# Pacing of the GpSimd queue during the column gather of the sorted-record phase

A Trainium2 kernel in raw Bass, reviewed for correctness before it was run.

## The reference

~~~python
import numpy as np
import jax
import jax.numpy as jnp
def _softmax(x, axis=-1):
    return jax.nn.softmax(x, axis=axis)
def _gelu(x):
    return jax.nn.gelu(x, approximate=True)
def _silu(x):
    return jax.nn.silu(x)
def _sigmoid(x):
    return jax.nn.sigmoid(x)
def _layernorm(x, axis=-1, eps=1e-05):
    m = jnp.mean(x, axis=axis, keepdims=True)
    v = jnp.var(x, axis=axis, keepdims=True)
    return (x - m) / jnp.sqrt(v + eps)
def _scatter_add(tgt, idx, src, axis=0):
    return tgt.at[idx].add(src)
def _segment_sum(src, seg, n):
    return jax.ops.segment_sum(src, seg, n)
kernel_name = 'mk_gps_d1_gnn_r8_93bc4c'
def setup_inputs(seed: int=0):
    np.random.seed(seed)
    _w = jnp.asarray
    def _rec_inputs():
        import jax
        import jax.numpy as jnp
        _gk = jax.random.key(seed)
        x = -0.0003713 + 1 * jax.random.normal(jax.random.fold_in(_gk, 1), (6250, 256), jnp.float32)
        _s = jax.random.randint(jax.random.fold_in(_gk, 2), (50000,), 0, 6250, jnp.int32)
        _d = jax.random.randint(jax.random.fold_in(_gk, 3), (50000,), 0, 6250, jnp.int32)
        _loop = jnp.arange(6250, dtype=jnp.int32)
        src = jnp.concatenate([_s, _d, _loop])
        dst = jnp.concatenate([_d, _s, _loop])
        _o = jnp.argsort(dst, stable=True)
        src = src[_o]
        dst = dst[_o]
        edge_weight = jax.random.uniform(jax.random.fold_in(_gk, 12), (106250,), jnp.float32, 0.0, 0.0624999)
        edge_weight_n2 = jax.random.uniform(jax.random.fold_in(_gk, 13), (106250,), jnp.float32, 0.0, 0.0624999)
        return (x, src, dst, edge_weight, edge_weight_n2)
    x, src, dst, edge_weight, edge_weight_n2 = _rec_inputs()
    def _L0_gnn_setup():
        import jax, jax.numpy as jnp
        import numpy as np
        N = 6250
        E = 100000
        D_IN = 256
        D_OUT = 256
        def _spmm(row, col, val, h, n_nodes):
            return jax.ops.segment_sum(val[:, None] * h[col], row, num_segments=n_nodes)
        if __name__ == '__main__':
            out = reference(**setup_inputs())
            print(out.shape, out.dtype)
        key = jax.random.key(seed)
        ks = jax.random.split(key, 12)
        stdv = 1.0 / np.sqrt(D_OUT)
        u = lambda k, shape, s: jax.random.uniform(k, shape, jnp.float32, -s, s)
        return {'x': jax.random.normal(ks[0], (N, D_IN), jnp.float32), 'val_low': jax.random.uniform(ks[1], (E,), jnp.float32) * (1.0 / 16.0), 'val_high': jax.random.uniform(ks[2], (E,), jnp.float32) * (1.0 / 16.0), 'weight_low': u(ks[3], (D_IN, D_OUT), stdv), 'weight_high': u(ks[4], (D_IN, D_OUT), stdv), 'weight_mlp': u(ks[5], (D_IN, D_OUT), stdv), 'att_vec_low': u(ks[6], (D_OUT, 1), 1.0), 'att_vec_high': u(ks[7], (D_OUT, 1), 1.0), 'att_vec_mlp': u(ks[8], (D_OUT, 1), 1.0), 'att_vec': u(ks[9], (3, 3), 1.0 / np.sqrt(3.0)), 'row': jax.random.randint(ks[10], (E,), 0, N), 'col': jax.random.randint(ks[11], (E,), 0, N)}
    _L0_gnn_all = _L0_gnn_setup()
    _L0_gnn_in = {k: v for k, v in _L0_gnn_all.items() if k in ('weight_low', 'weight_high', 'weight_mlp', 'att_vec_low', 'att_vec_high', 'att_vec_mlp', 'att_vec')}
    del _L0_gnn_all
    def _L0_mix_setup():
        import jax, jax.numpy as jnp
        import numpy as np
        MIDC = 256
        HEADS = 8
        HEADC = MIDC // HEADS
        EPS = 1e-05
        def _ln(x, gamma, beta):
            mu = jnp.mean(x, axis=-1, keepdims=True)
            var = jnp.var(x, axis=-1, keepdims=True)
            return (x - mu) * jax.lax.rsqrt(var + EPS) * gamma + beta
        key = jax.random.key(seed)
        ks = jax.random.split(key, 8)
        B, HW, C = (8, 512, MIDC)
        s = 1.0 / np.sqrt(C)
        return {'x': jax.random.normal(ks[0], (B, HW, C), jnp.float32), 'w_qkv': jax.random.normal(ks[1], (C, 3 * C), jnp.float32) * s, 'b_qkv': jnp.zeros((3 * C,), jnp.float32), 'kln_g': jnp.ones((HEADC,), jnp.float32), 'kln_b': jnp.zeros((HEADC,), jnp.float32), 'vln_g': jnp.ones((HEADC,), jnp.float32), 'vln_b': jnp.zeros((HEADC,), jnp.float32), 'w1': jax.random.normal(ks[2], (C, C), jnp.float32) * s, 'b1': jnp.zeros((C,), jnp.float32), 'w2': jax.random.normal(ks[3], (C, C), jnp.float32) * s, 'b2': jnp.zeros((C,), jnp.float32)}
    _L0_mix_all = _L0_mix_setup()
    _L0_mix_in = {k: v for k, v in _L0_mix_all.items() if k in ('w_qkv', 'b_qkv', 'kln_g', 'kln_b', 'vln_g', 'vln_b', 'w1', 'b1', 'w2', 'b2')}
    del _L0_mix_all
    def _L0_ffn_setup():
        import jax, jax.numpy as jnp
        import numpy as np
        B, S, D = (8, 512, 256)
        H = 4 * D
        CAPACITY = 0.5
        key = jax.random.key(seed)
        ks = jax.random.split(key, 6)
        x = jax.random.normal(ks[0], (B, S, D), dtype=jnp.float32)
        attention_mask = jnp.zeros((B, 1, 1, S), dtype=jnp.float32)
        wr = jax.random.normal(ks[1], (D, 1), dtype=jnp.float32) * 0.02
        br = jnp.zeros((1,), dtype=jnp.float32)
        w1 = jax.random.normal(ks[2], (D, H), dtype=jnp.float32) * 0.02
        b1 = jnp.zeros((H,), dtype=jnp.float32)
        w2 = jax.random.normal(ks[3], (H, D), dtype=jnp.float32) * 0.02
        b2 = jnp.zeros((D,), dtype=jnp.float32)
        return {'x': x, 'attention_mask': attention_mask, 'wr': wr, 'br': br, 'w1': w1, 'b1': b1, 'w2': w2, 'b2': b2}
    _L0_ffn_all = _L0_ffn_setup()
    _L0_ffn_in = {k: v for k, v in _L0_ffn_all.items() if k in ('attention_mask', 'wr', 'br', 'w1', 'b1', 'w2', 'b2')}
    del _L0_ffn_all
    return {'x': x, 'src': src, 'dst': dst, 'edge_weight': edge_weight, 'edge_weight_n2': edge_weight_n2, 'L0_gnn_weight_low': _L0_gnn_in['weight_low'], 'L0_gnn_weight_high': _L0_gnn_in['weight_high'], 'L0_gnn_weight_mlp': _L0_gnn_in['weight_mlp'], 'L0_gnn_att_vec_low': _L0_gnn_in['att_vec_low'], 'L0_gnn_att_vec_high': _L0_gnn_in['att_vec_high'], 'L0_gnn_att_vec_mlp': _L0_gnn_in['att_vec_mlp'], 'L0_gnn_att_vec': _L0_gnn_in['att_vec'], 'L0_mix_w_qkv': _L0_mix_in['w_qkv'], 'L0_mix_b_qkv': _L0_mix_in['b_qkv'], 'L0_mix_kln_g': _L0_mix_in['kln_g'], 'L0_mix_kln_b': _L0_mix_in['kln_b'], 'L0_mix_vln_g': _L0_mix_in['vln_g'], 'L0_mix_vln_b': _L0_mix_in['vln_b'], 'L0_mix_w1': _L0_mix_in['w1'], 'L0_mix_b1': _L0_mix_in['b1'], 'L0_mix_w2': _L0_mix_in['w2'], 'L0_mix_b2': _L0_mix_in['b2'], 'L0_ffn_attention_mask': _L0_ffn_in['attention_mask'], 'L0_ffn_wr': _L0_ffn_in['wr'], 'L0_ffn_br': _L0_ffn_in['br'], 'L0_ffn_w1': _L0_ffn_in['w1'], 'L0_ffn_b1': _L0_ffn_in['b1'], 'L0_ffn_w2': _L0_ffn_in['w2'], 'L0_ffn_b2': _L0_ffn_in['b2']}
def reference(x, src, dst, edge_weight, edge_weight_n2, L0_gnn_weight_low, L0_gnn_weight_high, L0_gnn_weight_mlp, L0_gnn_att_vec_low, L0_gnn_att_vec_high, L0_gnn_att_vec_mlp, L0_gnn_att_vec, L0_mix_w_qkv, L0_mix_b_qkv, L0_mix_kln_g, L0_mix_kln_b, L0_mix_vln_g, L0_mix_vln_b, L0_mix_w1, L0_mix_b1, L0_mix_w2, L0_mix_b2, L0_ffn_attention_mask, L0_ffn_wr, L0_ffn_br, L0_ffn_w1, L0_ffn_b1, L0_ffn_w2, L0_ffn_b2):
    import jax
    import jax.numpy as jnp
    def _L0_gnn_ref(x, val_low, val_high, weight_low, weight_high, weight_mlp, att_vec_low, att_vec_high, att_vec_mlp, att_vec, row, col):
        import jax, jax.numpy as jnp
        import numpy as np
        N = 6250
        E = 100000
        D_IN = 256
        D_OUT = 256
        def _spmm(row, col, val, h, n_nodes):
            return jax.ops.segment_sum(val[:, None] * h[col], row, num_segments=n_nodes)
        if __name__ == '__main__':
            out = reference(**setup_inputs())
            print(out.shape, out.dtype)
        n = x.shape[0]
        output_low = jax.nn.relu(_spmm(row, col, val_low, x @ weight_low, n))
        output_high = jax.nn.relu(_spmm(row, col, val_high, x @ weight_high, n))
        output_mlp = jax.nn.relu(x @ weight_mlp)
        T = 3.0
        logits = jnp.concatenate([output_low @ att_vec_low, output_high @ att_vec_high, output_mlp @ att_vec_mlp], axis=1)
        att = jax.nn.softmax(jax.nn.sigmoid(logits) @ att_vec / T, axis=1)
        return 3.0 * (att[:, 0:1] * output_low + att[:, 1:2] * output_high + att[:, 2:3] * output_mlp)
    def _L0_mix_ref(x, w_qkv, b_qkv, kln_g, kln_b, vln_g, vln_b, w1, b1, w2, b2):
        import jax, jax.numpy as jnp
        import numpy as np
        MIDC = 256
        HEADS = 8
        HEADC = MIDC // HEADS
        EPS = 1e-05
        def _ln(x, gamma, beta):
            mu = jnp.mean(x, axis=-1, keepdims=True)
            var = jnp.var(x, axis=-1, keepdims=True)
            return (x - mu) * jax.lax.rsqrt(var + EPS) * gamma + beta
        B, HW, C = x.shape
        bias = x
        qkv = (x @ w_qkv + b_qkv).reshape(B, HW, HEADS, 3 * HEADC)
        qkv = qkv.transpose(0, 2, 1, 3)
        q, k, v = jnp.split(qkv, 3, axis=-1)
        k = _ln(k, kln_g, kln_b)
        v = _ln(v, vln_g, vln_b)
        kv = jnp.einsum('bhnd,bhne->bhde', k, v) / HW
        out = jnp.einsum('bhnd,bhde->bhne', q, kv)
        out = out.transpose(0, 2, 1, 3).reshape(B, HW, C)
        ret = out + bias
        h = jax.nn.gelu(ret @ w1 + b1, approximate=False)
        return h @ w2 + b2 + bias
    def _L0_ffn_ref(x, attention_mask, wr, br, w1, b1, w2, b2):
        import jax, jax.numpy as jnp
        import numpy as np
        B, S, D = (8, 512, 256)
        H = 4 * D
        CAPACITY = 0.5
        b, s, d = x.shape
        weights = (jnp.einsum('bsd,do->bso', x, wr) + br)[..., 0]
        k = max(1, int(CAPACITY * s))
        kk = k - 1 if k > 1 else 1
        _, idx = jax.lax.top_k(weights, k)
        sel_idx = idx[:, :kk]
        sel = jnp.take_along_axis(x, sel_idx[:, :, None], axis=1)
        h = jax.nn.gelu(jnp.einsum('bkd,dh->bkh', sel, w1) + b1)
        y = jnp.einsum('bkh,hd->bkd', h, w2) + b2
        w_sel = jnp.take_along_axis(weights, sel_idx, axis=1)
        y = y * w_sel[..., None]
        batch_idx = jnp.arange(b)[:, None]
        processed = jnp.zeros_like(x).at[batch_idx, sel_idx].set(y)
        return processed + x
    xn = _layernorm(x, axis=-1)
    x = x + _L0_gnn_ref(xn, edge_weight, edge_weight_n2, L0_gnn_weight_low, L0_gnn_weight_high, L0_gnn_weight_mlp, L0_gnn_att_vec_low, L0_gnn_att_vec_high, L0_gnn_att_vec_mlp, L0_gnn_att_vec, src, dst) + _L0_mix_ref(xn[None], L0_mix_w_qkv, L0_mix_b_qkv, L0_mix_kln_g, L0_mix_kln_b, L0_mix_vln_g, L0_mix_vln_b, L0_mix_w1, L0_mix_b1, L0_mix_w2, L0_mix_b2)[0]
    x = x + _L0_ffn_ref(_layernorm(x, axis=-1)[None], L0_ffn_attention_mask, L0_ffn_wr, L0_ffn_br, L0_ffn_w1, L0_ffn_b1, L0_ffn_w2, L0_ffn_b2)[0]
    return x
_drawn_inputs = setup_inputs
def setup_inputs(seed=0):
    import zlib
    import numpy as np
    out = dict(_drawn_inputs(seed))
    spreads = {'L0_mix_b_qkv': (0.0, 0.1),
     'L0_mix_kln_g': (1.0, 0.6),
     'L0_mix_kln_b': (0.0, 0.45),
     'L0_mix_vln_g': (1.0, 0.596),
     'L0_mix_vln_b': (0.0, 0.404),
     'L0_mix_b1': (0.0, 0.1),
     'L0_mix_b2': (0.0, 0.1),
     'L0_ffn_b1': (0.0, 0.8),
     'L0_ffn_b2': (0.0, 0.8)}
    factors = {'edge_weight': 4.446,
     'edge_weight_n2': 4.297,
     'L0_gnn_att_vec_low': 8.0,
     'L0_gnn_att_vec_high': 8.0,
     'L0_gnn_att_vec_mlp': 8.0,
     'L0_gnn_att_vec': 6.058,
     'L0_ffn_wr': 5.682,
     'L0_ffn_w1': 6.332,
     'L0_ffn_w2': 5.936}
    for name, (base, spread) in spreads.items():
        noise = np.random.default_rng([zlib.crc32(name.encode()), seed]).standard_normal(out[name].shape)
        drawn = base * np.exp(spread * noise) if base else spread * noise
        out[name] = jnp.asarray(drawn.astype(out[name].dtype))
    for name, factor in factors.items():
        out[name] = (out[name] * factor).astype(out[name].dtype)
    return out
~~~

## The kernel before

This version passed the check below.

Parts that the change does not touch are left out, as marked.

~~~python
from contextlib import ExitStack
import concourse.bass as bass
from concourse import mybir
F32 = mybir.dt.float32
F16 = mybir.dt.float16
I32 = mybir.dt.int32
U16 = mybir.dt.uint16
BF16 = mybir.dt.bfloat16
ALU = mybir.AluOpType
ACT = mybir.ActivationFunctionType
AX = mybir.AxisListType
P = 128
BK = 64
HALF = 16
H1, H2 = 13, 8
HG = 7
BB = 28
GS = 14
REC = 3
GROUPS = BB // GS
GC = 30
OFF = 1800
GR = 32
VIS = 5
NBUF = 4
EPS = 1e-5
MAGIC = 1.5 * 2.0 ** 23
SENTINEL = -3.0e38
# ... lines 29 to 34 left out
def build(nc, a, out):
    N, D = a["x"].shape
    E = a["src"].shape[0]
    HID = a["L0_ffn_w1"].shape[1]
    T = -(-N // P)
    TAIL = N - (T - 1) * P
    NB = 2 * T
    KD = D // P
    KF = HID // P
    HEADS, HC = 8, 32
    HB = P // HC
    VW = P + HB
    SUMS = KD * VW
    KVW = SUMS + KD * HB
    G = -(-E // (P * BB))
    SLOTS = G * BB
    FULL = E // P
    REST = E - FULL * P
    PR = P
    UNITS = GC // REC
    STEPS = PR * UNITS
    CAP = REC * STEPS
    CHUNKS = G * STEPS
    NT = NB + 1
    NR = H1 * H2
    COLS = 4 * -(-(E + (REC - 1) * NB * G) // (4 * P))
    CBITS = COLS.bit_length()
    BOTH = 2 * VIS
    READ = COLS + BOTH
    NBLK = -(-READ // P)
    QUADS = COLS // 4
    SCAT = 16 * UNITS
    KEEP = max(1, int(0.5 * N)) - 1
    Q = T // 2
    NW = 26
    FOUR = 4
    NQ = -(-T // FOUR)
    MIX = NQ + 1
    SPILL = 0
    OUT = ((0, 4), (4, 10), (10, 18), (18, 26), (26, 34), (34, 42), (42, 49))
    assert D == 256 and HID == 1024 and T == 49 and NB < NT <= NR and G % 2 == 0 and G == 30
    assert BB * P + (REC - 1) * NB <= PR * GC and T == FOUR * (NQ - 1) + 1 and G >= 2 * MIX and BB * P + (REC - 1) * NB - OFF <= 2048 and OFF % GC == 0 and BB % HG == 0 and FULL < SLOTS
    assert CHUNKS * REC < 2 ** 17 and 2 * CBITS <= 24 and GR == 32 and BOTH == 10 and 8 * P >= COLS and READ * P <= CHUNKS * REC and CHUNKS * REC % P == 0 and NBLK == 7 and COLS % 4 == 0 and (NB * BK) // (BK * H2) < H1
    xn_dram = nc.dram_tensor("xn_rows", (N, D), F32).ap()
    xx_dram = nc.dram_tensor("x_plus_xn_rows", (N, D), F32).ap()
    rec_dram = nc.dram_tensor("sorted_records", (CHUNKS, 4 * REC), F32).ap()
    with ExitStack() as ctx:
        sems = {}
        def S(name):
            if name not in sems:
                sems[name] = ctx.enter_context(nc.semaphore(name))
            return sems[name]
        def sb(name, shape, dt=F32):
            return ctx.enter_context(nc.sbuf_tensor(name, shape, dt))
        AW = 26000
# ... lines 90 to 119 left out
        MIXED = r1.at
# ... lines 121 to 130 left out
        SORTED = r1.at
# ... lines 132 to 206 left out
                n *= m
            width = n if dt in (F32, I32) else -(-n // 2)
            at = lead[where]
            lead[where] = at + width
            assert lead[where] <= spare
            flat = (base if where == "base" else side)[0:shape[0], at:at + width]
            if dt != F32:
                flat = flat.bitcast(dt)
            if len(shape) == 2:
                return flat
            names = "abcd"[:len(shape) - 1]
            return flat.rearrange(f"p ({' '.join(names)}) -> p {' '.join(names)}", **dict(zip(names, shape[1:])))
        digit = lead_take("base", [P, 3, SLOTS], I32)
        h12 = lead_take("base", [P, 2, SLOTS], BF16)
        oh2 = lead_take("base", [P, SLOTS * H2], BF16)
        oh1 = lead_take("side", [P, SLOTS * H1], BF16)
        grid = lead_take("base", [P, H1, HG], I32)
        grid_eq = lead_take("base", [P, H1, HG])
        jmask = lead_take("base", [P, HG])
        hmask = lead_take("base", [P, H1])
        spread = lead_take("base", [P, H2, H1, H2])
        hsel = lead_take("base", [P, G * H2, HG])
        hcnt = lead_take("base", [P, G, H2])
        cnt_t = lead_take("base", [P, G])
        cnt_c = lead_take("base", [P, G])
        runs = lead_take("base", [P, G])
        runs_all = lead_take("base", [P, G])
        lposs = lead_take("base", [P, G])
        fill = lead_take("base", [P, G])
        incl = lead_take("base", [P, G])
        excl = lead_take("base", [P, G])
        gstart = lead_take("base", [P, 1])
        neg98 = lead_take("base", [P, 1])
        delta = lead_take("base", [P, G])
        ddi = lead_take("base", [P, G], I32)
        dlo = lead_take("base", [P, G], I32)
        pclip = lead_take("side", [1, NR])
        pint = lead_take("side", [1, NR], I32)
        ptab = lead_take("side", [1, NR], I32)
        pcol = lead_take("side", [1, NB + 1])
        starts = lead_take("side", [1, 2, NB])
        span = lead_take("side", [1, NB])
        over = lead_take("side", [1, NB])
        over_sum = lead_take("side", [1, NB])
        words = lead_take("side", [1, NB])
        far = r1.take([P, 2, NB])
        past = r1.take([P, 2, NB])
        last = r1.take([P, 6])
        twice = r1.take([P, BB, 2], BF16)
        cell_twice = r1.take([P, BB, 2], BF16)
        halfdiff = lead_take("side", [P, P])
        off_i = lead_take("side", [P, GC], I32)
        wqkv = lead_take("side", [P, KD, 3 * D])
        bqkv = lead_take("side", [P, 3 * D])
        wkv = lead_take("side", [P, KD, 2 * D])
        wq = lead_take("side", [P, KD, D])
        bkv = lead_take("side", [P, 2 * D])
        bkv3 = lead_take("side", [P, 2 * D], BF16)
        row_no = lead_take("side", [P, P], I32)
        lead["base"] = 0
        free = ht[:, :, :, :, :].rearrange("p a k u n -> p (a k u n)")
        rest = free[:, 0:2 * D]
        part = free[:, 2 * D:3 * D].bitcast(BF16)
        b2f = free[:, 3 * D:4 * D]
        b2m = w1p[:, 0, :]
        kn = lead_take("base", [P, FOUR, D])
        vs = lead_take("base", [P, FOUR, KD, VW])
        sq = lead_take("base", [P, FOUR, 2 * D])
        fold = lead_take("base", [P, 2, KD, P])
        wqt = lead_take("base", [P, KD, D])
        atm = lead_take("base", [P, KD, D])
        ident = sb("ident", [P, P])
        ones_f = sb("ones_f", [P, P])
        ones_b = sb("ones_b", [P, P], BF16)
        before = sb("before", [P, P], BF16)
        zero_b = sb("zero_b", [P, KVW], BF16)
        iota_b = sb("iota_b", [P, NR], BF16)
        iota15 = sb("iota15", [P, 15])
        ramp = sb("ramp", [P, NR], I32)
        io64 = sb("io64", [P, BK])
        packed = sb("packed", [1, NB], I32)
        more_at = sb("more_at", [1, NB], I32)
        free_word = sb("free_word", [P, 1], I32)
        bq = sb("bq", [P, KD])
        gam_v = sb("gam_v", [P, HC])
        bet_v = sb("bet_v", [P, HC])
        gam_k = sb("gam_k", [P, 1])
        bet_k = sb("bet_k", [P, 1])
        b1m = sb("b1m", [P, KD])
        att9 = sb("att9", [P, 9])
        br = sb("br", [P, 1])
        b1f = sb("b1f", [P, KF])
        b2f3 = sb("b2f3", [P, D], BF16)
        st6 = sb("st6", [P, 6])
        mv = sb("mv", [P, 2])
        kv_sum = sb("kv_sum", [P, 2 * KD])
        kv_row = sb("kv_row", [P, 2 * KD])
        bp = sb("bp", [P, KD])
        b1p = sb("b1p", [P, KD])
        lg = sb("lg", [P, 3])
        l3 = sb("l3", [P, T])
        sg = sb("sg", [P, 8, 3])
        nr = sb("nr", [P, 8])
        nri = sb("nri", [P, 2], I32)
        const_1_5 = sb("const_1_5", [P, 1])
        att_neg = sb("att_neg", [P, 3, 3])
        att_prod = sb("att_prod", [P, 3, 3])
        wall = sb("wall", [P, T])
        ybuf = sb("ybuf", [P, D])
        kc = sb("kc", [P, 16])
        eqb = sb("eqb", [P, T], BF16)
        bank = [ctx.enter_context(nc.psum_tensor(f"bank{i}", [P, 512], F32)) for i in range(8)]
        psT = bank[2].rearrange("p (k u n) -> p k u n", k=KD, u=2)
        KVB = (3, 4, 6, 7)
        RANKS = GROUPS * NB
        DEST = 320
        block = ctx.enter_context(nc.Block())
        def schedule(eng, slot):
            for n in range(MIX):
                slot(n, n % 2, n if n < NQ else None, n + 1 if n + 1 < NQ else None, n - 1 if 0 < n <= NQ else None, None, None)
            early = NQ - SPILL
            for n in range(MIX, G):
                a = n - MIX
                slot(n, n % 2, None, None, None, a if a < early else None, a - 1 if 0 < a <= early else None)
            for k in range(SPILL + 1):
                a = early + k
                slot(G + k, k % 2, None, None, None, a if a < NQ else None, a - 1 if k else None)
        def is_batch(g):
            return not isinstance(g, int) or 0 <= g < G
        def in_slot(g):
            return is_batch(g) and not (isinstance(g, int) and g == 0)
        def parity(a, par):
            return a % 2 if isinstance(a, int) else par
        def tiles_of(a):
            return 1 if isinstance(a, int) and a == NQ - 1 else FOUR
        def pairs_of(a):
            return ((0, 1),) if tiles_of(a) == 1 else ((0, 2), (1, 2))
        def bucket_word(eng, b):
            return eng.value_load(packed[0:1, b:b + 1], min_val=0, max_val=2 ** (2 * CBITS) - 1)
        def first_col(eng, word):
            return eng.snap(word % 2 ** CBITS, min_val=0, max_val=COLS - 1)
        def extra_cols(eng, word):
            return eng.snap((word // 2 ** CBITS) % 2 ** CBITS, min_val=0, max_val=COLS - 1)
        def extras_so_far(eng, b):
            return eng.value_load(more_at[0:1, b:b + 1], min_val=0, max_val=COLS - 1)
        def pipeline(eng, stage, end):
            for i in range(T + 1):
                stage(i, i < T, i > 0, i > 1, i > 2)
            end()
        def quad_rows(dram, a):
            v = dram[ds(a * FOUR * P, FOUR * P), :] if not isinstance(a, int) else dram[a * FOUR * P:(a + 1) * FOUR * P, :]
            return v.rearrange("(t p) d -> p t d", p=P)
        def tail_rows(dram):
            return dram[(T - 1) * P:N, :]
        a_in = a
        @block.sync
        def _(sp):
            sp.wait_ge(S("raw_padded"), 3)
            for k, name in ((0, "src"), (3, "dst"), (1, "edge_weight"), (2, "edge_weight_n2")):
                v = a[name]
                dst = raw[:, k, :].bitcast(I32) if k in (0, 3) else raw[:, k, :]
                sem = S("src_loaded") if k == 0 else S("raw_loaded")
                with nc.allow_non_contiguous_dma(reason="the few edges beyond whole columns"):
                    sp.dma_start(dst[:, 0:FULL], v[0:FULL * P].rearrange("(p t) -> p t", p=P)).then_inc(sem, 16)
                    sp.dma_start(dst[0:REST, FULL:FULL + 1], v[FULL * P:E].rearrange("(p t) -> p t", t=1)).then_inc(sem, 16)
            sp.dma_start(wqkv[:, :, :], a["L0_mix_w_qkv"].rearrange("(k p) n -> p k n", p=P)).then_inc(S("qkv_loaded"), 16)
            sp.dma_start(bqkv[:, :], a["L0_mix_b_qkv"].rearrange("(o n) -> o n", o=1).to_broadcast([P, 3 * D])).then_inc(S("qkv_loaded"), 16)
            def load_x(a, par):
                wait(sp, S("xn_ready"), a - 1)
                sp.sem_inc(S("sp_tick"), 1)
                sem = S(f"x_loaded{par}")
                if tiles_of(a) == 1:
                    sp.dma_start(xl[0:TAIL, par, 0, :], tail_rows(a_in["x"])).then_inc(sem, 16)
                else:
                    sp.dma_start(xl[:, par, :, :], quad_rows(a_in["x"], a)).then_inc(sem, 16)
            def store_xn(a):
                sp.wait_ge(S("xn_ready"), a + 1)
                sp.sem_inc(S("sp_tick"), 1)
                if tiles_of(a) == 1:
                    sp.dma_start(tail_rows(xn_dram), xs[0:TAIL, 0, :]).then_inc(S("xn_stored"), 16)
                else:
                    sp.dma_start(quad_rows(xn_dram, a), xs[:, :, :]).then_inc(S("xn_stored"), 16)
            def store_xx(a, par):
                sp.wait_ge(S("xx_ready"), a + 1)
                sp.sem_inc(S("sp_tick"), 1)
                if tiles_of(a) == 1:
                    sp.dma_start(tail_rows(xx_dram), xl[0:TAIL, par, 0, :]).then_inc(S("xn_stored"), 16)
                else:
                    sp.dma_start(quad_rows(xx_dram, a), xl[:, par, :, :]).then_inc(S("xn_stored"), 16)
            load_x(0, 0)
            sp.dma_start(b2m, a["L0_mix_b2"].rearrange("(o n) -> o n", o=1).to_broadcast([P, D])).then_inc(S("b2_loaded"), 16)
            sp.dma_start(b2f, a["L0_ffn_b2"].rearrange("(o n) -> o n", o=1).to_broadcast([P, D])).then_inc(S("b2_loaded"), 16)
            load_x(1, 1)
            cols = dict(reason="biases by partition")
            sp.dma_start(att_mlp[:, :], a["L0_gnn_att_vec_mlp"].rearrange("d o -> o d").to_broadcast([P, D])).then_inc(S("w_loaded"), 16)
            sp.dma_start(br[:, :], a["L0_ffn_br"].rearrange("(o n) -> o n", o=1).to_broadcast([P, 1])).then_inc(S("w_loaded"), 16)
            sp.dma_start(att9[:, :], a["L0_gnn_att_vec"].rearrange("(o a) b -> o (a b)", o=1).to_broadcast([P, 9])).then_inc(S("w_loaded"), 16)
            for r, t in ((a["L0_mix_vln_g"], gam_v), (a["L0_mix_vln_b"], bet_v)):
                sp.dma_start(t[:, :], r.rearrange("(o n) -> o n", o=1).to_broadcast([P, HC])).then_inc(S("w_loaded"), 16)
            with nc.allow_non_contiguous_dma(**cols):
                sp.dma_start(b1m[:, :], a["L0_mix_b1"].rearrange("(k p) -> p k", p=P)).then_inc(S("w_loaded"), 16)
                sp.dma_start(b1f[:, :], a["L0_ffn_b1"].rearrange("(k p) -> p k", p=P)).then_inc(S("w_loaded"), 16)
                for hh in range(P // HC):
                    for r, t in ((a["L0_mix_kln_g"], gam_k), (a["L0_mix_kln_b"], bet_k)):
                        sp.dma_start(t[hh * HC:(hh + 1) * HC, :], r.rearrange("(p o) -> p o", o=1)).then_inc(S("w_loaded"), 16)
                for h in range(HEADS):
                    j, hh = h // 4, h % 4
                    sp.dma_start(bq[hh * HC:hh * HC + HC, j:j + 1],
                                 a["L0_mix_b_qkv"][h * 3 * HC:h * 3 * HC + HC].rearrange("(p o) -> p o", o=1)).then_inc(S("w_loaded"), 16)
            sp.wait_ge(S("wkv_ready"), 1)
            for t, name in ((w1m, "L0_mix_w1"), (w2m, "L0_mix_w2"), (wmlp, "L0_gnn_weight_mlp")):
# ... lines 418 to 450 left out
                sp.wait_ge(S(f"scattered{par}"), SCAT * (G // 2))
            rows = rec_dram.rearrange("c f -> (c f)").rearrange("(r w) -> r w", w=4 * P)
            for k in range(NBLK):
                n = min(P, READ - k * P)
                sp.dma_start(rec_rows[0:n, k, :], rows[k * P:k * P + n, :]).then_inc(S("rec_loaded" if k else "rec_first"), 16)
            sp.wait_ge(S("rec_turned"), NBLK)
            for t, name in ((w1f, "L0_ffn_w1"), (w2f, "L0_ffn_w2")):
                sp.dma_start(t[:, :, :], a[name].rearrange("(k p) n -> p k n", p=P)).then_inc(S("ffn_loaded"), 16)
            sp.wait_ge(S("frees_known"), 1)
            for q in range(QUADS):
                sp.wait_ge(S(f"gathered{q % (GR // 4)}"), 64 * (q // (GR // 4)) + 64)
                sp.sem_inc(S("g_ready"), 4 if q + 1 < QUADS else 4 + BOTH)
                if q % 2 == 1 and 4 * q + 12 < COLS:
                    group = (q + 1) // 2 + 1
                    if group >= GR // 8:
                        word = sp.value_load(free_word[group:group + 1, 0:1], min_val=1, max_val=2 ** 19 - 1)
                        used = sp.snap(word % 256, min_val=1, max_val=255)
                        used_x = sp.snap(word // 256, min_val=1, max_val=2 ** 11 - 1)
                        sp.wait_ge(S("sel_used"), used)
                        sp.sem_inc(S("sp_tick"), 1)
                        sp.wait_ge(S("sel_x_used"), used_x)
                        sp.sem_inc(S("col_free"), 8)
            for n, (t0, t1) in enumerate(OUT):
                sp.wait_ge(S("out_ready"), n + 1)
                full = min(t1, T - 1)
                sp.dma_start(out[t0 * P:full * P, :].rearrange("(t p) d -> p t d", p=P),
                             base[:, t0 * D:full * D].rearrange("p (t d) -> p t d", d=D)).then_inc(S("out_stored"), 16)
            sp.dma_start(out[(T - 1) * P:N, :], base[0:TAIL, (T - 1) * D:T * D]).then_inc(S("out_stored"), 16)
            sp.wait_ge(S("out_stored"), 16 * (len(OUT) + 1))
        @block.gpsimd
        def _(pool):
            def const(ins):
                ins.then_inc(S("const"), 1)
            pool.memset(raw[:, 0, :].bitcast(I32)[:, FULL:SLOTS], NB * BK).then_inc(S("raw_padded"), 1)
            pool.memset(raw[:, 3, :].bitcast(I32)[:, FULL:SLOTS], 0).then_inc(S("raw_padded"), 1)
            pool.memset(raw[:, 1:3, FULL:SLOTS], 0.0).then_inc(S("raw_padded"), 1)
            const(pool.iota(grid[:, :, :], pattern=[[HG, H1], [1, HG]], base=0, channel_multiplier=-1))
            const(pool.iota(ramp[:, :], pattern=[[1, NR]], base=0, channel_multiplier=0))
            const(pool.memset(ident[:, :], 0.0))
            const(pool.memset(ones_f[:, :], 1.0))
            const(pool.memset(ones_b[:, :], 1.0))
            const(pool.memset(before[:, :], 1.0))
            const(pool.memset(before_f[:, :], 1.0))
            const(pool.memset(halfdiff[:, :], 0.0))
            const(pool.memset(zero_b[:, :], 0.0))
            const(pool.iota(row_no[:, :], pattern=[[1, P]], base=-OFF // GC, channel_multiplier=0))
            const(pool.iota(qiota[:, :], pattern=[[1, UNITS]], base=0, channel_multiplier=UNITS))
            const(pool.iota(off_i[:, :], pattern=[[1, GC]], base=0, channel_multiplier=GC))
            pool.wait_ge(S("const"), 12)
            const(pool.affine_select(out=ident[:, :], in_=ident[:, :], compare_op=ALU.not_equal, fill=1.0,
                                     base=0, pattern=[[-1, P]], channel_multiplier=1))
            const(pool.affine_select(out=before[:, :], in_=before[:, :], compare_op=ALU.is_ge, fill=0.0,
                                     base=-1, pattern=[[1, P]], channel_multiplier=-1))
            const(pool.affine_select(out=before_f[:, :], in_=before_f[:, :], compare_op=ALU.is_ge, fill=0.0,
                                     base=-1, pattern=[[1, P]], channel_multiplier=-1))
            const(pool.affine_select(out=halfdiff[:, :], in_=halfdiff[:, :], compare_op=ALU.not_equal, fill=1.0,
                                     base=0, pattern=[[-1, P]], channel_multiplier=1))
            pool.wait_ge(S("const"), 16)
            const(pool.affine_select(out=halfdiff[:, :], in_=halfdiff[:, :], compare_op=ALU.not_equal, fill=-1.0,
                                     base=1, pattern=[[-1, P]], channel_multiplier=1))
            pool.iota(iota_q[:, :].rearrange("p (u q) -> p u q", u=UNITS), pattern=[[1, UNITS], [UNITS, PR]], base=0, channel_multiplier=0,
                      allow_small_or_imprecise_dtypes=True).then_inc(S("const"), 1)
            pieces = [0]
            def piece(ins):
                pieces[0] += 1
                ins.then_inc(S("parts_step"), 1)
                pool.wait_ge(S("parts_step"), pieces[0])
            def three_parts(rows3, v, w):
                r, h = rest[0:65, 0:w], part[0:65, 0:w]
                piece(pool.memset(rows3, 0.0))
                v = v[0:65, :]
                for k in range(3):
                    piece(pool.tensor_copy(rows3[32 * k:32 * k + 1, :], v[32 * k:32 * k + 1, :]))
                    if k < 2:
                        piece(pool.tensor_copy(h, v))
                        piece(pool.tensor_sub(r, v, h))
                        v = r
            pool.wait_ge(S("b2_loaded"), 32)
            three_parts(b2m3[:, :], b2m, D)
            three_parts(b2f3[:, :], b2f, D)
            pool.wait_ge(S("bkv_ready"), 1)
            three_parts(bkv3[:, :], bkv[:, :], 2 * D)
            pool.memset(kvbd[:, :, :], 0.0).then_inc(S("parts_ready"), 1)
            def scatter(g, par):
                pool.wait_ge(S("rec_staged"), g + 1)
                pool.sem_inc(S("pool_tick"), 1)
                pool.wait_ge(S("idx_ready"), g + 1)
                pool.sem_inc(S("pool_tick"), 1)
                for u in range(UNITS):
                    pool.indirect_dma_start(
                        rec_dram, bass.IndirectOffsetOnAxis(ap=idx[0:PR, par, u:u + 1], axis=0),
                        stage_rec[0:PR, par, u * 4 * REC:(u + 1) * 4 * REC], None).then_inc(S(f"scattered{par}"), 16)
            for g in range(G):
                scatter(g, g % 2)
            pool.wait_ge(S("xn_stored"), 32 * NQ)
            for c in range(COLS):
                if c % P == 0:
                    pool.wait_ge(S("rec_set"), 2 * (c // P) + 1)
                    pool.sem_inc(S("pool_tick"), 1)
                if c % 8 == 0 and c >= GR:
                    pool.wait_ge(S("col_free"), c + 8 - GR)
                    pool.sem_inc(S("pool_tick"), 1)
                pool.indirect_dma_start(
                    gring[:, c % GR, :], None, xn_dram,
                    bass.IndirectOffsetOnAxis(ap=rring[:, c, 3:4].bitcast(I32), axis=0)).then_inc(S(f"gathered{c % GR // 4}"), 16)
        @block.vector
        def _(dve):
            chain = [0]
            def step(ins, do_wait=True):
                chain[0] += 1
                ins.then_inc(S("dve_step"), 1)
                if do_wait:
                    dve.wait_ge(S("dve_step"), chain[0])
            dve.wait_ge(S("raw_padded"), 3)
            dve.wait_ge(S("src_loaded"), 16 * 2)
            src_i = raw[:, 0, :].bitcast(I32)
            step(dve.tensor_scalar(digit[:, 0, :], src_i, 6, None, ALU.logical_shift_right), False)
            step(dve.tensor_scalar(digit[:, 1, :], src_i, 9, None, ALU.logical_shift_right), False)
            step(dve.tensor_scalar(digit[:, 2, :], src_i, 6, H2 - 1, ALU.logical_shift_right, ALU.bitwise_and))
            step(dve.tensor_copy(h12[:, 0, :], digit[:, 1, :]), False)
            step(dve.tensor_copy(h12[:, 1, :], digit[:, 2, :]))
            for half in range(2):
                c0, n = half * SLOTS // 2, SLOTS // 2 // HG
                for k, (o, w) in enumerate(((oh1, H1), (oh2, H2))):
                    ov = o.rearrange("p (g h j) -> p g h j", h=w, j=HG)[:, half * n:(half + 1) * n]
                    for v in range(w):
                        dve.tensor_scalar(ov[:, :, v, :], h12[:, k, c0:c0 + n * HG].rearrange("p (g j) -> p g j", j=HG), float(v), None,
                                          ALU.is_equal).then_inc(S("digits_ready"), 1)
            dve.wait_ge(S("const"), 17)
            step(dve.tensor_scalar(grid_eq[:, :, :], grid[:, :, :], 0.0, None, ALU.is_equal), False)
            step(dve.tensor_copy(iota_b[:, :], ramp[:, :]), False)
            step(dve.memset(spread[:, :, :, :], 0.0))
            step(dve.tensor_reduce(jmask[:, :], grid_eq[:, :, :].rearrange("p h j -> p j h"), AX.X, ALU.add), False)
            step(dve.tensor_reduce(hmask[:, :], grid_eq[:, :, :], AX.X, ALU.add))
            for k in range(H2):
                w = H1 if k < NB - (H1 - 1) * H2 else H1 - 1
                step(dve.tensor_copy(spread[:, k, 0:w, k], hmask[:, 0:w]), False)
            step(dve.tensor_scalar(neg98[:, :], ident[:, NB:NB + 1], -1.0, None, ALU.mult), False)
            step(dve.tensor_copy(bkt[:, :], digit[:, 0, :]), False)
            step(dve.tensor_copy(row_iota[:, :], row_no[:, :]), False)
            step(dve.tensor_tensor(earlier[:, :, :], iota_b[:, 0:GS].unsqueeze(2).to_broadcast([P, GS, GS]),
                                   iota_b[:, 0:GS].unsqueeze(1).to_broadcast([P, GS, GS]), ALU.is_gt), False)
            step(dve.tensor_copy(io64[:, :], ramp[:, 0:BK]), False)
            step(dve.tensor_copy(off[:, :], off_i[:, :]))
            bkt3 = bkt[:, :].rearrange("p (u j) -> p u j", j=GS)
            prod4 = prod[:, :, :].rearrange("p (s j) b -> p s j b", s=GROUPS)
            same4 = same[:, :, :].rearrange("p (s j) k -> p s j k", s=GROUPS)
            def one_hot(g):
                dve.tensor_copy(twice[:, :, :], bkt[:, ds(g * BB, BB)].unsqueeze(2).to_broadcast([P, BB, 2])).then_inc(S("twice_set"), 1)
                if not (isinstance(g, int) and g == 0):
                    dve.tensor_scalar(diag[0:NB, :], ident[0:NB, 0:NB], lpo[0:NB, ds(g, 1)], None, ALU.mult)
                dve.wait_ge(S("twice_set"), g + 1)
                for s in range(GROUPS):
                    t = slice(s * GS, (s + 1) * GS)
                    ins = dve.tensor_tensor(oh[:, t, :].rearrange("p j (h e) -> p j h e", e=2),
                                            twice[:, t, :].unsqueeze(2).to_broadcast([P, GS, NB // 2, 2]),
                                            iota_b[:, 0:NB].rearrange("p (h e) -> p h e", e=2).unsqueeze(1).to_broadcast([P, GS, NB // 2, 2]),
                                            ALU.is_equal)
                ins.then_inc(S("oh_set"), 1)
            def sum_hots(g):
                dve.wait_ge(S("oh_set"), g + 1)
                wait(dve, S("rank_ready"), g)
                h = oh[:, :, :].rearrange("p (s j) b -> p s j b", s=GROUPS)
                H = GS // 2
                with nc.allow_low_precision(reason="whole numbers up to fourteen"):
                    dve.tensor_tensor(many[:, :, :, :], h[:, :, 0:H], h[:, :, H:GS], ALU.add).then_inc(S("many_set"), 1)
                    dve.wait_ge(S("many_set"), 4 * g + 1)
                    dve.tensor_tensor(many[:, :, 0:3], many[:, :, 0:3], many[:, :, 4:7], ALU.add).then_inc(S("many_set"), 1)
                    dve.wait_ge(S("many_set"), 4 * g + 2)
                    dve.tensor_tensor(many[:, :, 0:2], many[:, :, 0:2], many[:, :, 2:4], ALU.add).then_inc(S("many_set"), 1)
                    dve.wait_ge(S("many_set"), 4 * g + 3)
                    dve.tensor_tensor(many[:, :, 0], many[:, :, 0], many[:, :, 1], ALU.add).then_inc(S("many_set"), 1)
            def find_ties(g):
                b = bkt3[:, ds(g * GROUPS, GROUPS), :]
                dve.tensor_tensor(same4, b.unsqueeze(3).to_broadcast([P, GROUPS, GS, GS]),
                                  b.unsqueeze(2).to_broadcast([P, GROUPS, GS, GS]), ALU.is_equal).then_inc(S("same_set"), 1)
                dve.wait_ge(S("same_set"), g + 1)
                dve.tensor_tensor(prod4[:, :, :, NB:NB + GS], same4, earlier[:, :, :].unsqueeze(1).to_broadcast([P, GROUPS, GS, GS]),
                                  ALU.mult).then_inc(S("ties_set"), 1)
            def pick_rank(g):
                dve.wait_ge(S("rank_copied"), g + 1)
                dve.tensor_tensor(prod4[:, :, :, 0:NB], oh[:, :, :].rearrange("p (s j) b -> p s j b", s=GROUPS),
                                  rankf[:, :].rearrange("p (s b) -> p s b", s=GROUPS).unsqueeze(2).to_broadcast([P, GROUPS, GS, NB]),
                                  ALU.mult).then_inc(S("prod_set"), 1)
            def place(g, par):
                dve.wait_ge(S("prod_set"), g + 1)
                dve.wait_ge(S("ties_set"), g + 1)
                H = (NB + GS) // 2
                Q1 = 28
                with nc.allow_low_precision(reason="whole numbers below 2 ** 13, one of a bucket's and at most thirteen ties"):
                    dve.tensor_tensor(prod[:, :, 0:H], prod[:, :, 0:H], prod[:, :, H:2 * H], ALU.add).then_inc(S("prod_half"), 1)
                    dve.wait_ge(S("prod_half"), 2 * g + 1)
                    dve.tensor_tensor(prod[:, :, 0:H - Q1], prod[:, :, 0:H - Q1], prod[:, :, Q1:H], ALU.add).then_inc(S("prod_half"), 1)
                    dve.wait_ge(S("prod_half"), 2 * g + 2)
                    dve.tensor_reduce(posi[:, :], prod[:, :, 0:Q1], AX.X, ALU.add).then_inc(S("pos_set"), 1)
                dve.wait_ge(S("pos_set"), g + 1)
                dve.tensor_scalar(thirtieth[:, :], posi[:, :], 0.5 - GC / 2, 1.0 / GC, ALU.add, ALU.mult).then_inc(S("cell_set"), 1)
                dve.wait_ge(S("cell_set"), g + 1)
                if not (isinstance(g, int) and g < 2):
                    dve.wait_ge(S("quot_ready"), GROUPS * g - GROUPS)
                if isinstance(g, int) and g == G - 1:
                    step(dve.tensor_scalar(row_of[:, par, :], thirtieth[:, :], MAGIC, -MAGIC, ALU.add, ALU.add))
                    dve.tensor_tensor(row_of[:, par, :], row_of[:, par, :], pad_off[:, :], ALU.add).then_inc(S("pos_ready"), 1)
                else:
                    dve.tensor_scalar(row_of[:, par, :], thirtieth[:, :], MAGIC, -MAGIC, ALU.add, ALU.add).then_inc(S("pos_ready"), 1)
                dve.scalar_tensor_tensor(raw[:, 3, ds(g * BB, BB)], raw[:, 3, ds(g * BB, BB)], -float(OFF), posi[:, :], ALU.add, ALU.subtract).then_inc(S("from_pos"), 1)
            def cells(g, par):
                dve.wait_ge(S("pos_ready"), g + 1)
                dve.scalar_tensor_tensor(cell_twice[:, :, :], row_of[:, par, :].unsqueeze(2).to_broadcast([P, BB, 2]), -float(GC),
                                         posi[:, :].unsqueeze(2).to_broadcast([P, BB, 2]), ALU.mult, ALU.add).then_inc(S("cell_twice_set"), 1)
                dve.wait_ge(S("cell_twice_set"), g + 1)
# ... lines 662 to 870 left out
            M = H1 * HG
            PER = 8
# ... lines 873 to 956 left out
            def extras(b, lo, more):
                with dve.If(more > 0):
                    done = extras_so_far(dve, b)
                    with dve.Fori(0, more) as e:
                        at = dve.snap((lo + e + VIS) * 4, min_val=0, max_val=(COLS - 1) * 4)
                        dve.wait_ge(S("sel_x_used"), dve.snap(done + e + 1))
                        hot(here_x[:, :].unsqueeze(1), b, at, 1).then_inc(S("here_x_set"), 1)
                        dve.wait_ge(S("here_x_set"), dve.snap(done + e + 1))
                        weigh(msel_x[:, :].rearrange("p (c v n) -> p c v n", c=1, v=2), here_x[:, :].unsqueeze(1), at, 1).then_inc(S("sel_x_ready"), 1)
            def bucket(b):
# ... lines 967 to 969 left out
                wait(dve, S("sel_used"), 2 * b + 1 - NBUF)
                select(b, 2 * b, dve.snap(lo * 4, min_val=0, max_val=(COLS - 1) * 4))
                extras(b, lo, more)
                wait(dve, S("sel_used"), 2 * b + 2 - NBUF)
                select(b, 2 * b + 1, dve.snap((lo + more + VIS) * 4, min_val=0, max_val=(COLS - 1 + VIS) * 4))
            def post_a(i):
                n0 = 13 * i
# ... lines 977 to 1292 left out
        def _(pe):
            def mm(out_, lhsT, rhs, start, stop, **kw):
                return pe.matmul(out_, lhsT, rhs, start=start, stop=stop, **kw)
            def ranks(g):
                pe.wait_ge(S("many_set"), 4 * g + 4)
                wait(pe, S("idx_ready"), 1 if isinstance(g, int) and g == 1 else g - 1)
                R = bank[0][:, 0:RANKS]
# ... lines 1300 to 1305 left out
            M = H1 * HG
            W = H2 * HG
            PER = 8
# ... lines 1309 to 1607 left out
_INS = ["x", "src", "dst", "edge_weight", "edge_weight_n2",
# ... lines 1609 to 1613 left out
def kernel(**inputs):
# ... lines 1615 to 1619 left out
    for name in _INS:
        v = np.ascontiguousarray(inputs[name])
        arrays[f"in_{name}"] = v
        args[name] = nc.dram_tensor(f"in_{name}", v.shape, mybir.dt.from_np(v.dtype), kind="ExternalInput").ap()
    out = nc.dram_tensor("out_0", inputs["x"].shape, F32, kind="ExternalOutput").ap()
# ... lines 1625 to 1628 left out
~~~

## The change

The gather phase issues one indirect DMA per record column from the GpSimd queue, up to COLS of them, with a ring of GR columns in flight. The change spaces these issues out by putting a one-element-per-partition memset of a scratch tensor `pause` after each gather. The last P // 2 columns are left unpaced so that the tail drains at full speed. The scratch holds no data that any other instruction uses, so the results are meant to stay as they were.

~~~diff
--- before.py
+++ after.py
@@ -308,8 +308,9 @@
         sg = sb("sg", [P, 8, 3])
         nr = sb("nr", [P, 8])
         nri = sb("nri", [P, 2], I32)
         const_1_5 = sb("const_1_5", [P, 1])
+        pause = sb("pause", [P, 1])
         att_neg = sb("att_neg", [P, 3, 3])
         att_prod = sb("att_prod", [P, 3, 3])
         wall = sb("wall", [P, T])
         ybuf = sb("ybuf", [P, D])
@@ -552,8 +553,10 @@
                     pool.sem_inc(S("pool_tick"), 1)
                 pool.indirect_dma_start(
                     gring[:, c % GR, :], None, xn_dram,
                     bass.IndirectOffsetOnAxis(ap=rring[:, c, 3:4].bitcast(I32), axis=0)).then_inc(S(f"gathered{c % GR // 4}"), 16)
+                if c < COLS - P // 2:
+                    pool.memset(pause[:, :], 0.0)
         @block.vector
         def _(dve):
             chain = [0]
             def step(ins, do_wait=True):
~~~

## The check

The check is the build for the chip, then a run in the instruction-level simulator with its race detector on. The run must end, and the outputs must be finite and agree with the reference within bounds. The ways it can end:

A. it passes
B. a data race: two accesses to the same memory (SBUF, PSUM or DRAM) that nothing orders, a PSUM bank conflict among them
C. a semaphore race: a wait that different increments can meet, or an increment or clear that is not ordered with a wait and can change what the wait sees
D. deadlock or hang: instructions wait on each other for ever, whether the build finds the cycle, the simulator stops, or the run times out
E. NaN or inf turns up in an output or on the way
F. wrong values: finite, but they differ from the reference by more than the check allows
G. a read of memory that was never written or still holds another tile's data, or an access out of bounds
H. the build refuses the kernel: no space, an operand or instruction that the hardware rules do not allow, or a check of the builder such as low-precision accumulation
I. the chip stops the program with an error

## The review, before the run

**What changed.** There is one new SBUF tensor, `pause = sb("pause", [P, 1])`. There is one new instruction, `pool.memset(pause[:, :], 0.0)`, under `if c < COLS - P // 2`. With E = 106250, NB = 98 and G = 30, COLS is 4 * ceil(112130 / 512) = 880. The loop therefore emits 816 memsets, for c = 0 to 815. It is a Python loop, so all are unrolled.

**Write after write on `pause` (least trusted place).** Every memset writes the same 128 words. No memset carries a `then_inc`, and nothing on Pool waits for the one before. Between two of them stands only an indirect DMA and, on some columns, a wait on `rec_set` or `col_free` followed by a `sem_inc` on `pool_tick`, none of which says anything about the memset.
- All writers are on one engine. The Trainium skill's GPSIMD Engine Reference says that core k serves the same 16 partitions of every instruction and starts instruction N+1 once it has finished its share of N. Two memsets over the same partitions are therefore ordered core by core.
- The hazard that page describes is a read of partitions which another core wrote. No instruction reads `pause`.
- A detector that wants a semaphore between any two overlapping same-engine writes would still report it. The surrounding code gives no clear precedent. `piece(...)` in `three_parts` waits after every Pool instruction, but most of those are also reads after writes.
- The value is 0.0 every time, so order cannot alter data.

**Other access to `pause`.** The tensor comes from `sb`, outside the `lead_take` and `r1.take` regions that are reused. No other engine or DMA names it, so there is no cross-engine conflict.

**`gring` and `gathered`.** The DMA into `gring[:, c % GR, :]` keeps its own increment, `.then_inc(S(f"gathered{c % GR // 4}"), 16)`. The memset comes after the completed statement and does not take that increment. SP waits for `64 * (q // (GR // 4)) + 64`, which is four DMAs of 16 per quad. This is unchanged.

**`col_free`.** Pool waits for `c + 8 - GR`, at most 872 + 8 - 32 = 848. SP adds 8 for odd q from 5 to 215, which is 106 times, or 848. The counts match and the memset adds none.

**Deadlock.** The memset waits on no semaphore. At c = 32 Pool needs the increment SP makes at q = 5, which needs columns 0 to 23; these were issued already. Pacing delays the gathers but cannot close a cycle. If DVE holds the shared port, the memset waits for one instruction only.

**Waits and ticks.** Each `pool.wait_ge` in the loop is followed at once by `pool.sem_inc(S("pool_tick"), 1)`. The memset sits after the DMA, so no wait becomes attached to a different instruction.

**Latent timing faults.** Slower gathers shift SP, DVE and PE in time. Reuse of the ring is still held by `col_free`, `sel_used` and `sel_x_used`, and reads by `gathered` and `g_ready`. None of these depends on speed.

**Space and alignment.** The tensor takes 4 bytes per partition before any padding. SBUF offers about 208 KiB, and the large allocations are in parts not shown, so the margin cannot be computed. An overflow from one such tensor would need an almost exactly full allocation. Tensors declared later, such as `att_neg`, `ybuf` and `eqb`, may move, but by a whole number of 4-byte words.

**Build rules.** A fp32 memset of [128, 1] in SBUF is a plain Pool instruction. `diag` on DVE shows that an instruction without `then_inc` is accepted.

**Numerics and uninitialised reads.** No value changes. `pause` is written and never read.

**Run length.** 816 one-element memsets add little to a kernel with 880 indirect gathers.

Chances: A 0.64, B 0.24, C 0.01, D 0.02, E 0.01, F 0.01, G 0.01, H 0.05, I 0.01.

Forecast: A

## The result

The version failed with a data race.

~~~text
RaceCondition: Single-core race (core 0)
WRITE(pause) without proper synchronization with prior op WRITE(pause) which is Pool instruction #353, but this WRITE is only synchronized with Pool instructions through #51.
Prior Instruction I-3681 :  PL Memset out=[dt.float32@pause_set:[[1, 128], [1, 1]]] mode=Const constant=0 
Current Instruction I-3685 :  PL Memset out=[dt.float32@pause_set:[[1, 128], [1, 1]]] mode=Const constant=0 
~~~

## The repair

A later version passed the same check. Against the failing version:

~~~diff
--- before.py
+++ after.py
@@ -549,19 +549,20 @@
                     pool.wait_ge(S("rec_set"), 2 * (c // P) + 1)
                     pool.sem_inc(S("pool_tick"), 1)
                 if c % 8 == 0 and c >= GR:
                     pool.wait_ge(S("col_free"), c + 8 - GR)
                     pool.sem_inc(S("pool_tick"), 1)
                 pool.indirect_dma_start(
                     gring[:, c % GR, :], None, xn_dram,
                     bass.IndirectOffsetOnAxis(ap=rring[:, c, 3:4].bitcast(I32), axis=0)).then_inc(S(f"gathered{c % GR // 4}"), 16)
                 if c < COLS - P // 2:
-                    pool.memset(pause[:, :], 0.0)
+                    wait(pool, S("paused"), c)
+                    pool.memset(pause[:, :], 0.0).then_inc(S("paused"), 1)
         @block.vector
         def _(dve):
             chain = [0]
             def step(ins, do_wait=True):
                 chain[0] += 1
                 ins.then_inc(S("dve_step"), 1)
                 if do_wait:
                     dve.wait_ge(S("dve_step"), chain[0])
             dve.wait_ge(S("raw_padded"), 3)
~~~

## Why

**The fault.** The change puts `pool.memset(pause[:, :], 0.0)` in the gather loop under `if c < COLS - P // 2`. All of these memsets write the same `[P, 1]` tensor. None carries a `then_inc`, so no semaphore records that one has finished. With COLS = 880 there are 816 of them, for c = 0 to 815.

Between one memset and the next the loop always has an indirect DMA. It has a wait only on some trips: on `rec_set` when c is a multiple of 128, and on `col_free` when c is a multiple of 8 and at least 32. Trips such as c = 0 and c = 1 have no wait at all between their two memsets. Nothing the detector accepts then orders the second write after the first.

**The message.** It names this pair: both instructions are Pool memsets with output `pause_set` and constant 0. It says that the later one is synchronized with Pool instructions only "through #51", while the earlier one is "#353".

The gap fits the first two trips. Going forward from the memset of `kvbd`, the shown Pool code issues G * UNITS = 30 * 10 = 300 scatter DMAs, then one gather, then the first memset of `pause`. That is 302 instructions if waits and `sem_inc` are not numbered, and 353 - 51 = 302. On that reading #51 is the `kvbd` memset that increments `parts_ready`, and #353 is the memset of c = 0. The numbering rule is not shown, and counted the same way from the top of the shown Pool block the `kvbd` memset is the 46th, which leaves five instructions unaccounted for. This is a likely reading and not a proof.

The message also shows that the detector does not take program order on Pool as an order between two writes. It counts what a semaphore wait has established. The scatter and gather DMAs report through `scattered` and `gathered`, which speak for DMAs; no semaphore speaks for the memset.

**The repair.** Two lines act together:
- `.then_inc(S("paused"), 1)` on the memset records its completion.
- `wait(pool, S("paused"), c)` before the next one makes Pool wait for it.

The memsets run on every trip from c = 0 up to 815 without a gap, so exactly c of them precede trip c. Each memset adds 1, so the wait for c demands all earlier memsets. `paused` has no other user in the lines shown. At c = 0 the wait asks for nothing that has not happened. The body of `wait` is left out, but other calls pass it values of 0 or less in the same way.

Both parts are needed. The increment without the wait would order nothing, and the wait without the increment would never be met from c = 1 on. The repair contains no other change.

It is a true ordering: each memset now starts after the one before it has completed. It changes no output, because the value is always 0.0 and no shown line reads `pause`. Leaving the memset out would also remove the fault, since the earlier version without it passed.

**Not settled.** The detector stopped at one pair. Whether later pairs, after a `col_free` wait, would also have been reported is not run. What the memsets do to the timing is not shown either.

## On a chip

Probably no harm: every memset writes the same 0.0 to the same partitions, and no shown line reads `pause`. The Trainium skill's GPSIMD Engine Reference says that each core serves the same partitions in every instruction and starts the next once its own share is finished, so the danger it describes, reading what another core wrote, does not arise here. No run on a chip is shown.

## The review in hindsight

The review found the exact place, called it the least trusted, and then forecast A with 0.64 against 0.24 for B.

What went wrong is the weight put on "Two memsets over the same partitions are therefore ordered core by core." That argues from how the hardware behaves, and nothing here shows it to be wrong. But the forecast let it outweigh the review's own remark that a detector which wants a semaphore "would still report it", and the check names the race detector separately.

The review also said that "The surrounding code gives no clear precedent" and that most Pool instructions under `piece(...)` are reads after writes. But `piece(pool.memset(rows3, 0.0))` is followed by a copy that reads `v` and writes into `rows3`. That is a pure write after write on one engine, and the code waits between the two.

The precedent from `diag` was used only to show that a missing `then_inc` builds. `diag` is followed on the same engine by an instruction that increments `oh_set`, and `sum_hots` makes DVE wait for that. The gather loop has no such later increment: on some trips Pool raises `pool_tick` by a bare `sem_inc`, and no shown line waits for it.

The other counts (COLS, `col_free` reaching 848, the ring) stand.

## What to carry to other kernels

When a change adds a scratch write inside a loop, count its own repeats as accesses: here two writes of the same bytes by the same engine (Pool) were a pair that the race detector wanted ordered by a semaphore, even though the value is constant and nobody reads it. Look for an increment on the write, or on a later compute instruction of that engine (an increment on a nop or a bare `sem_inc`, with no wait on the write or drain before it, is not a completion signal), and a wait on it before the next write. DMA completion semaphores in the same loop need not supply that order. Keep the question of harm on the chip apart from the question of what the detector accepts.
